# A change to a kernel

A Trainium2 kernel in raw Bass. Each change is traced through the code before it is run; then its result is given, and at the end why.

## The inputs

From the reference program:

~~~python
kernel_name = 'mk_conv_seq_d4_conv_nhwc768_r4_d43897'
~~~

The reference program's inputs, by name, type and shape:

~~~text
x: float32 [4, 16, 16, 192]
L0_conv_norm1_scale: float32 [192]
L0_conv_norm1_bias: float32 [192]
L0_conv_qkv_w: float32 [192, 576]
L0_conv_qkv_b: float32 [576]
L0_conv_rel_pos_h: float32 [27, 16]
L0_conv_rel_pos_w: float32 [27, 16]
L0_conv_proj_w: float32 [192, 192]
L0_conv_proj_b: float32 [192]
L0_conv_norm2_scale: float32 [192]
L0_conv_norm2_bias: float32 [192]
L0_conv_fc1_w: float32 [192, 768]
L0_conv_fc1_b: float32 [768]
L0_conv_fc2_w: float32 [768, 192]
L0_conv_fc2_b: float32 [192]
L1_conv_w1: float32 [8, 24, 24, 2]
L1_conv_b1: float32 [8, 24, 2]
L1_conv_w2: float32 [8, 24, 24, 2]
L1_conv_b2: float32 [8, 24, 2]
L2_conv_ln1_w: float32 [192]
L2_conv_ln1_b: float32 [192]
L2_conv_qkv_w: float32 [192, 576]
L2_conv_qkv_b: float32 [576]
L2_conv_proj_w: float32 [192, 192]
L2_conv_proj_b: float32 [192]
L2_conv_rel_pos_h: float32 [27, 16]
L2_conv_rel_pos_w: float32 [27, 16]
L2_conv_ln2_w: float32 [192]
L2_conv_ln2_b: float32 [192]
L2_conv_fc1_w: float32 [192, 768]
L2_conv_fc1_b: float32 [768]
L2_conv_fc2_w: float32 [768, 192]
L2_conv_fc2_b: float32 [192]
L3_conv_w1: float32 [2, 8, 24, 24]
L3_conv_b1: float32 [2, 8, 24]
L3_conv_w2: float32 [2, 8, 24, 24]
L3_conv_b2: float32 [2, 8, 24]
~~~

## The kernel

This version passes the check below. Parts that the changes do not touch are left out, as marked.

~~~python
from contextlib import ExitStack
import numpy as np
import concourse.bass as bass
from concourse import mybir
F32 = mybir.dt.float32
ALU = mybir.AluOpType
ACT = mybir.ActivationFunctionType
AX = mybir.AxisListType.X
IMAGES, SIDE, CH = 4, 16, 192
WIN = 14
EDGE = SIDE - WIN
PLACES = SIDE * SIDE
TOKENS = IMAGES * PLACES
TILES = TOKENS // 128
HALF = CH // 2
# ... lines 16 to 19 left out
HEADS, HD = 12, 16
SLOTS = HEADS // 4
GROUP = 2 * HD
# ... lines 23 to 25 left out
MAIN_KEYS = WIN * WIN
MAX_ROW, PAD_ROW, ONE_ROW = 2 * WIN, 2 * WIN + 1, GROUP - 1
SIDE_REAL = IMAGES * WIN * EDGE
CORNER = EDGE * EDGE
EDGE_REAL = SIDE_REAL + 2 * CORNER
# ... lines 31 to 33 left out
UNITS = 2 * SLOTS
PER_GROUP = 3
PAD_BLOCKS = UNITS * 4
BIG = 1e30
HALF_COLS = SIDE // 2 + 1
MODES = SIDE * HALF_COLS
MCHUNK = MODES // 2
FULL = 128
LEFT = MODES - FULL
LEFT_AT = IMAGES * FULL
OUT_ORDER = (1, 3, 0, 2)
LAMBDA = 0.01
EPS = (1e-6, 1e-5)
# ... lines 47 to 49 left out
FOLD = HALF + 1
# ... lines 51 to 54 left out
VALUE_HALF = (0, 1, 0)
OTHER_HALF = [(n + HD) % GROUP for n in range(GROUP)]
# ... lines 57 to 62 left out
    for at in range(n):
# ... lines 64 to 77 left out
        for at, (b, r, w) in enumerate(real):
# ... lines 79 to 82 left out
def _edge_codes():
    asking, asked = np.zeros((32, 2, 2, EDGE_REAL), np.float32), np.zeros((32, 2, 2, EDGE_KEYS), np.float32)
    for kind in range(2):
        rows = HD * (1 - kind) + np.arange(WINDOWS)
        for e, real in enumerate(_edge_places()):
            for at, (b, r, w) in enumerate(real):
                one = rows[IMAGES + b % 2 if r >= WIN and w >= WIN else b]
                asking[one, kind, e, at] = 1.0
                asked[rows, kind, e, at] = -BIG
                asked[one, kind, e, at] = 0.0
# ... lines 93 to 104 stand in the diff
    return slice(at, at + QUART)
def _read(r):
    return slice(SHIFT * (1 - r), SHIFT * (1 - r) + QUART)
def _by_modes(table, left):
    out = np.zeros((128, 2 + IMAGES, PLACES))
    out[:, 0:2] = table[:, :FULL].transpose(1, 0, 2)
    for b, rows in enumerate(left):
        for (part, k), (sign, src) in rows.items():
# ... lines 113 to 115 left out
def constants():
# ... lines 117 to 131 left out
    inverse = _by_modes(np.fft.irfft2(spec, s=(SIDE, SIDE), norm="ortho").reshape(2, MODES, PLACES),
# ... lines 133 to 143 left out
    for half in range(2):
# ... lines 145 to 168 left out
def taken_out(j):
    who = PROJ[j][3]
    return who, sum(2 if p[:2] in (("c", 0), ("c", 2)) else 1 for p in PROJ[:j + 1] if p[3] == who)
def queries_out(j):
    who, count = taken_out(j)
    return who, count - 1
def produced(j):
    return sum(4 if p[0] in ("rel_h", "rel_w") else 1 for p in PROJ[:j + 1])
def job(kind, group, part):
# ... lines 178 to 190 stand in the diff
    return u // 2
def queries(b):
    return MAIN_KEYS if b < EDGES else EDGE_REAL
def key_tiles(b):
    return 2 if b < EDGES else PER_GROUP
def steps_of_group(n):
    return 2 * key_tiles(GROUPS[n][1])
# ... lines 198 to 202 left out
def quarter(steps, q):
    return range(-(-steps * q // 4), -(-steps * (q + 1) // 4))
# ... lines 205 to 211 left out
def edge_row(l, step):
    names = list(ROW_STEPS)
    return l * sum(ROW_STEPS.values()) + sum(ROW_STEPS[n] for n in names[:names.index(step) + 1])
def stats_taken(g):
    return 9 * g + 4
def means_taken(g):
    return 9 * g + 8
def variances_taken(g):
# ... lines 220 to 235 stand in the diff
    pass
def build(nc, t, out):
    ctx = ExitStack()
    with ctx:
        def sb(name, shape):
            return ctx.enter_context(nc.sbuf_tensor(name, shape, F32))
        def sem(name):
            return ctx.enter_context(nc.semaphore(name))
        m = Named()
        m.banks = ctx.enter_context(nc.psum_tensor("banks", [128, 8, 512], F32))
        m.bank = [m.banks[:, i] for i in range(8)]
# ... lines 247 to 266 left out
        m.log = sb("log_of_sums", [128, 2, PER_GROUP * 128])
        m.recip = sb("recip", [128, 2, PER_GROUP * 128])
        m.inverse = sb("inverse_sums", [128, 2, PER_GROUP * 128])
        m.part = sb("divided_part", [128, 2, PER_GROUP * 128])
# ... lines 271 to 282 left out
        m.q, at = carve(att, 0, 128, SLOTS, TOKENS)
        m.r, at = carve(att, at, 128, SLOTS, TOKENS)
        m.k, at = carve(att, at, 128, 2, TOKENS)
        m.oT, _ = carve(att, at, 128, 2, TOKENS)
        m.qw, _ = carve(att, at, 128, SLOTS, TOKENS)
        m.hidT, _ = carve(arena, 0, 128, HID_TILES, TOKENS)
        m.probsT, _ = carve(arena, 0, 128, P_RING, 4, 2 * MAIN_KEYS)
        m.xf, at = carve(arena, 0, 128, 2, 2, IMAGES * MODES)
        m.o2, at = carve(arena, at, 128, 2, IMAGES, CH)
        m.o2_left, at = carve(arena, at, 128, CH)
        m.clip1, at = carve(arena, at, 128, 2, 2 * CH)
        m.o1, at = carve(arena, at, 128, 2, 2, IMAGES * MODES)
        m.mix, at = carve(arena, 0, 128, IMAGES, 2, 2, FOLD)
        m.ef, at = carve(arena, at, 128, 2, 2, 2, FOLD)
        m.hpart, at = carve(arena, at, 128, 2, 2 * MODES)
        m.z, at = carve(arena, at, 128, 2, IMAGES, MODES)
        m.an, at = carve(arena, at, 128, 2, IMAGES * MODES)
        m.ak, at = carve(arena, at, 128, 2, IMAGES * MODES)
        qflat = att
        m.o1n, at = carve(qflat, 0, 128, 2, 2, IMAGES * MODES)
        m.o2k, at = carve(qflat, at, 128, 2, IMAGES * MODES)
        m.s, at = carve(qflat, at, 128, 2, IMAGES * MODES)
        m.clip3, at = carve(qflat, at, 128, 2, IMAGES * MODES)
        m.hs, at = carve(qflat, at, 128, 2, IMAGES * MODES)
        m.hef, at = carve(qflat, at, 128, 2, 2, MODES)
        m.gb, at = carve(qflat, at, 128, 2, IMAGES, CH)
        m.gb_left, at = carve(qflat, at, 128, CH)
        m.folded, at = carve(qflat, at, 128, IMAGES, 2, 2, FOLD)
# ... lines 311 to 367 left out
        A = [attention_sems(0), attention_sems(1)]
# ... lines 369 to 381 left out
        def inner(ap):
            return raster(ap)[:, :, 0:WIN, 0:WIN]
        def pieces(ap, e):
            wide = raster(ap)
            if e == 0:
                return wide[:, 0:2, :, WIN:SIDE], wide[:, 2:4, 0:WIN, WIN:SIDE]
            return wide[:, 0:2, WIN:SIDE, 0:WIN], wide[:, 2:4, WIN:SIDE, :]
        def in_pieces(ap, e):
            first = 2 * SIDE * EDGE if e == 0 else 2 * WIN * EDGE
            rows = (SIDE, WIN) if e == 0 else (EDGE, EDGE)
            return [ap[:, at].rearrange("k (b r w) -> k b r w", b=2, r=r) for at, r in zip((slice(0, first), slice(first, EDGE_REAL)), rows)]
        def by_columns(ap):
            return ap.rearrange("k (b w r) -> k b w r", b=2, r=SIDE)
        def row(j):
            return slice(GROUP * j, GROUP * (j + 1))
# ... lines 397 to 409 left out
        def key_rows(b):
            return slice(0, 128 if b < EDGES else EDGE_KEYS)
        def values_of(n, j, tile):
            slot, b = GROUPS[n]
            at = 2 * b + tile
            if b == EDGES:
                slot, e = divmod(units(n)[tile], 2)
                at = TILES + e
            lo = V_BLOCK[slot] + GROUP * j
# ... lines 419 to 424 stand in the diff
        def v_values(tile, rows=slice(None)):
            wide = m.v[rows, tile, 0:SLOTS * V_STEP].rearrange("k (s n) -> k s n", s=SLOTS)
            return wide[:, :, 0:4 * GROUP].rearrange("k s (h c) -> k s h c", c=GROUP)[:, :, :, 0:HD]
# ... lines 428 to 445 left out
        def max_rows_of(n, block):
# ... lines 447 to 451 left out
            dst = m.r[MAX_ROW::GROUP, slot, PLACES * b:PLACES * (b + 1)].rearrange("j (a q) -> j a q", a=2)[:, :, lo:lo + 32]
# ... lines 453 to 549 left out
        def _(pool):
            pool.memset(m.v[:, TILES:TILES + 2, :], 0.0).then_inc(v_ones_set, 1)
            pool.wait_ge(v_ones_set, 1)
            for slot in range(SLOTS):
                pool.memset(v_part(slot, 1 - VALUE_HALF[slot]), 1.0).then_inc(v_ones_set, 1)
            pool.memset(m.v[:, 0:TILES, 8 * GROUP:2 * V_STEP], 0.0).then_inc(v_ones_set, 1)
            pool.memset(m.v[:, 0:TILES, 2 * V_STEP + 4 * GROUP:], 0.0).then_inc(v_ones_set, 1)
            pool.memset(m.edgeR[:, :, EDGE_REAL:], 0.0)
            def attention(l, x_ready):
                s, wl = A[l], w[l]
                pool.wait_ge(s.proj_in.dve, taken_out(job("rel_w", SIDE // 2 - 1, 0))[1])
                for e in range(2):
                    for slot in range(SLOTS):
                        for to, of in zip(in_pieces(m.edgeR[:, 2 * slot + e], e), pieces(m.r[:, slot], e)):
                            ins = pool.tensor_copy(to, of)
                    ins.then_inc(edge_rows, 1)
# ... lines 566 to 568 left out
                def edge(slot):
# ... lines 570 to 578 left out
                            pool.tensor_scalar(to, of, c["slot_cols"][:, SLOTS + slot:SLOTS + slot + 1], None, ALU.mult)
                    bias, own = wl["vecs"][:, 13 + slot:14 + slot], m.edgeK[:, 2 * slot:2 * slot + 2]
                    pool.tensor_copy(own[:, :, EDGE_REAL:], bias.unsqueeze(2).broadcast_to([128, 2, PADS])).then_inc(s.edge_inputs, 1)
                    pool.wait_ge(s.edge_inputs, edge_masked(slot))
                    pool.tensor_tensor(own, own, c["key_codes"][:, kind], ALU.add).then_inc(s.edge_inputs, 1)
                def shift_pads():
                    pool.wait_ge(edge_rows, edge_row(l, "largest"))
                    rel = m.edgeT[:, :, 0:2 * WIN].rearrange("k n (d i) -> k n d i", d=2)
                    for part, at in enumerate((slice(0, EDGE), slice(EDGE, WIN))):
                        least = m.padmax[:, :, :, part].unsqueeze(3).broadcast_to([128, PAD_BLOCKS, 2, at.stop - at.start])
                        pool.tensor_tensor(m.padexp[:, :, :, at], rel[:, :, :, at], least, ALU.subtract).then_inc(edge_rows, 1)
                def pad_rows():
# ... lines 591 to 598 stand in the diff
                    pool.wait_ge(s.inverses_moved, n + 1)
# ... lines 600 to 641 stand in the diff
                        b = n - 2
                        x_ready(pool, b)
                        pool.wait_ge(s.bias_scaled, 2)
                        pool.tensor_tensor(m.xb[:, b], m.x[:, b], wl["rows"][:, 0:1].broadcast_to([128, 2, CH]), ALU.add)\
# ... lines 646 to 653 left out
            pool.tensor_scalar(f1.w1[:, 2], f1.w1[:, 1], -1.0, None, ALU.mult).then_inc(weights_mixed, 1)
            lower, upper = slice(0, 64), slice(64, 128)
            pool.tensor_tensor(f3.mix1[:, 0], f3.w[:, 0], f3.w[:, 1], ALU.add).then_inc(half_set, 1)
# ... lines 657 to 662 left out
            pool.tensor_scalar(imag, imag, -1.0, None, ALU.mult).then_inc(weights_mixed, 1)
# ... lines 664 to 666 left out
            pool.tensor_tensor(f3.mix_nk[upper], f3.pairs[upper, 0], f3.pairs[upper, 1], ALU.add).then_inc(half_set, 1)
            pool.wait_ge(half_set, 6)
            pool.tensor_tensor(f3.mix_k[lower], f3.pairs[lower, 0], f3.pairs[lower, 1], ALU.add).then_inc(half_set, 1)
            pool.wait_ge(half_set, 7)
            for mixed in (f3.mix1, f3.mix_k, f3.mix_diag, f3.mix_nk):
                pool.tensor_scalar(mixed[:], mixed[:], 0.5, None, ALU.mult).then_inc(weights_mixed, 1)
            pool.wait_ge(weights_mixed, 6)
            pool.wait_ge(ident_loaded, 16)
            pool.tensor_tensor(f3.mix_diag[:], f3.mix_diag[:], c["ident"][:, :].unsqueeze(1).broadcast_to([128, 2, 128]), ALU.add).then_inc(weights_mixed, 1)
            for n, side in enumerate((-LAMBDA, LAMBDA)):
                pool.tensor_scalar(f3.bounds[:, n], f3.b[:, 6:8], -1.0, side, ALU.mult, ALU.add).then_inc(weights_mixed, 1)
            attention(1, lambda eng, b: eng.wait_ge(S1.inv.dve, b + 1))
        @block.tensor
        def _(pe):
# ... lines 681 to 692 left out
            def out_project(s, wl, b):
                pe.wait_ge(s.weighed, attended(OUT_AT[b] - 1))
                for tile in range(2):
                    for part in range(2):
                        at = PLACES * b + 128 * tile
                        last = mm(m.bank[out_bank(b)][:, CH * tile:CH * (tile + 1)], m.oT[:, part, at:at + 128], wl["proj"][:, part],
                                  start=part == 0, stop=part == 1)
                last.then_inc(s.out_proj.pe, 1)
# ... lines 701 to 757 left out
            def score(l, h, steps):
# ... lines 759 to 777 left out
                for step in steps:
                    with_rel = step % 2
                    for j in heads:
# ... lines 781 to 795 left out
                        ins = mm(o, asking, asked, start=not with_rel, stop=bool(with_rel))
                        if step == steps_of(h) - 1:
                            ins.then_inc(s.scores, 1)
            def steps_of(h):
                return steps_of_group(h // 2) if in_pairs(h) else 2
            def turn(l, n, pair, steps):
                s = A[l]
                slot, b = GROUPS[n]
                heads = range(4) if pair is None else range(2 * pair, 2 * pair + 2)
                cols = queries(b)
                if 0 in steps:
                    if n == 0:
                        pe.wait_ge(s.bias_scaled, 2)
                    elif pair == 0:
# ... lines 810 to 817 stand in the diff
                    tile, with_rel = divmod(step, 2)
                    for j in heads:
                        last = mm(m.bank[4 + j][key_rows(b), cols * tile:cols * (tile + 1)], keys_of(n, j, tile)[with_rel],
                                  queries_of(n, j, tile)[with_rel], start=not with_rel, stop=bool(with_rel))
                        if step == steps_of_group(n) - 1:
                            last.then_inc(s.turned[j // 2], 1)
# ... lines 824 to 843 stand in the diff
                s, wl = A[l], w[l]
                if l == 0:
                    pe.wait_ge(ones_set, 1)
                    for _ in range(WARM_UPS):
                        mm(m.bank[7][:, 0:2 * MAIN_KEYS], m.probsT[:, 0, 0, 0:128], m.probsT[:, 0, 0, :], start=True, stop=True)
# ... lines 849 to 862 left out
                for part in range(2):
                    last = mm(m.bank[2][:, 0:CH], wl["vecs"][:, 16 + part:17 + part].broadcast_to([128, 128]), wl["proj"][:, part],
                              start=part == 0, stop=part == 1)
                last.then_inc(s.out_proj.pe, 1)
                score(l, 2 * FIRST, range(steps_of(2 * FIRST)))
# ... lines 868 to 896 stand in the diff
                    if not short:
                        if j in (0, HID_TILES):
                            pe.wait_ge(s.ln[1].act, g + 1)
# ... lines 900 to 905 left out
                    ins = mm(m.bank[j % 8][:, :], wl["fc1"][rows, half, 128 * hid:128 * (hid + 1)], m.yT[rows, half, 512 * g:512 * (g + 1)],
                             start=not short, stop=short)
                    if short:
                        ins.then_inc(s.fc1.pe, 1)
# ... lines 910 to 916 left out
                for b in range(IMAGES):
                    pe.wait_ge(s.fc1.act, HID_TILES * (b // 2 + 1))
                    for tile in range(2):
                        at = PLACES * b + 128 * tile
                        for hid in range(HID_TILES):
                            last = mm(m.bank[4 + b][:, CH * tile:CH * (tile + 1)], m.hidT[:, hid, at:at + 128], wl["fc2"][:, hid],
                                      start=hid == 0, stop=hid == HID_TILES - 1)
                    last.then_inc(s.fc2.pe, 1)
            def spectral1():
                pe.wait_ge(spectral_loaded, 16 * SPECTRAL_LOADS)
                for j in range(8):
# ... lines 928 to 934 left out
                    last.then_inc(S1.fwd.pe, 1)
# ... lines 936 to 973 left out
                            last = mm(m.bank[4 + b][:, CH * tile:CH * (tile + 1)], c["inverse"][:, row, 128 * tile:128 * (tile + 1)], o2,
                                      start=n == 0, stop=n == 2)
# ... lines 976 to 1078 left out
        def _(act):
# ... lines 1080 to 1082 left out
            def root(ln, g):
# ... lines 1084 to 1087 left out
                run(m.rstd[:, own], m.std[:, own], ACT.Exp, scale=-0.5).then_inc(ln.std, 1)
                if shared(ln, g):
                    act.wait_ge(ln.rstd, g + 1)
                    for i in (4 * g + 2, 4 * g + 3):
                        run(m.xn[:, i], m.x[:, i // 2, i % 2], ACT.Identity, scale=m.rstd[:, i:i + 1], bias=m.shift[:, i:i + 1]).then_inc(ln.std, 1)
            def take_norm(wl, ln, bank0, col, g):
                act.wait_ge(ln.pe, 2 * g + 1)
                run(m.yT[:, 0, 512 * g:512 * (g + 1)], m.bank[bank0 + 2 * g][:, :], ACT.Identity,
                    scale=wl["vecs"][:, col:col + 1], bias=wl["vecs"][:, col + 2:col + 3]).then_inc(ln.act, 1)
            def attention(l):
                s, wl = A[l], w[l]
# ... lines 1099 to 1105 left out
                for j, (kind, g, part, who) in enumerate(PROJ):
# ... lines 1107 to 1110 left out
                    if kind == "c":
                        for slot in range(2):
                            cols = slice(512 * part, 512 * (part + 1))
                            by = c["slot_cols"][:, slot:slot + 1], m.q_bias[:, l, slot:slot + 1]
                            ins = run(m.q[:, slot, cols], bank[:, :], ACT.Identity, scale=by[0], bias=by[1])
                        ins.then_inc(s.proj_in.act, 1)
                        for slot in range(2):
                            by = c["slot_cols"][:, slot:slot + 1], m.q_bias[:, l, slot:slot + 1]
                            ins = run(by_columns(m.qw[:, slot, cols]), bank[:, :].rearrange("k (b r w) -> k b w r", b=2, r=SIDE), ACT.Identity,
                                      scale=by[0], bias=by[1])
                    elif kind == "rel_h":
                        ins = run(m.r[:, :, :].rearrange("k s (b r w) -> k r (s b) w", b=IMAGES, r=SIDE)[:, 2 * g:2 * g + 2],
                                  bank[:, 0:2 * 192].rearrange("k (r n w) -> k r n w", r=2, w=SIDE), ACT.Identity, bias=c["slot_cols"][:, 2 * SLOTS:2 * SLOTS + 1])
                    elif kind == "v":
                        for tile in range(2):
                            ins = run(v_values(2 * g + tile), bank[:, CH * tile:CH * (tile + 1)].rearrange("k (s h c) -> k s h c", s=SLOTS, c=HD), ACT.Copy)
                    ins.then_inc(s.proj_in.act, 1)
                def take_weighed(n):
# ... lines 1129 to 1154 stand in the diff
                    act.dma_start(*max_rows_of(0, block)).then_inc(s.max_rows[0], 16)
                for n, (slot, b) in enumerate(GROUPS):
                    cols, keys = key_tiles(b) * queries(b), key_rows(b)
                    for pair in range(2):
                        act.wait_ge(s.turned[pair], 2 * (n + 1))
                        if pair == 0 and n >= P_RING:
# ... lines 1161 to 1176 stand in the diff
                invert(N_GROUPS - 1)
                root(s.ln[1], 0)
                take_norm(wl, s.ln[1], 4, 9, 0)
                root(s.ln[1], 1)
                load_table(ACT.Gelu)
                for j in range(2 * HID_TILES):
                    g, hid = divmod(j, HID_TILES)
                    if j == 3:
                        take_norm(wl, s.ln[1], 4, 9, 1)
# ... lines 1186 to 1188 left out
            def spectral1():
                for j in range(0, 8, 2):
# ... lines 1191 to 1195 left out
                    run(left, src[:, :, FULL:MODES], ACT.Copy, scale=1.0 / SIDE).then_inc(S1.fwd.act, 1)
                for j in range(0, 8, 2):
# ... lines 1198 to 1200 left out
                    run(m.o1[:, half, 0, cols], m.bank[4 + j % 4][:, 0:cols.stop - cols.start], ACT.Relu,
                        bias=f1.b1[:, 2 * half:2 * half + 1]).then_inc(S1.mlp1.act, 1)
            def spectral3():
# ... lines 1204 to 1209 left out
                run(m.hpart[0:FOLD, 0, :], m.bank[0][0:FOLD, 0:2 * MODES], ACT.Copy).then_inc(S3.fwd.act, 1)
# ... lines 1211 to 1214 left out
                for g in range(2):
                    act.wait_ge(S3.chan.pe, 2 * g + 1)
                    run(m.ak[:, 0, 2 * MODES * g:2 * MODES * (g + 1)], m.bank[4 + 2 * g][:, 0:2 * MODES], ACT.Copy).then_inc(S3.chan.act, 1)
                for j in range(0, 8, 2):
                    half, g = j // 4, j // 2 % 2
                    act.wait_ge(S3.mlp1.pe, j + 1)
                    run(m.o1n[:, half, 0, 2 * MODES * g:2 * MODES * (g + 1)], m.bank[j % 4][:, 0:2 * MODES], ACT.Relu,
                        bias=f3.b[:, 2 * half:2 * half + 1]).then_inc(S3.mlp1.act, 1)
                for j in range(4):
                    half, g = divmod(j, 2)
                    act.wait_ge(S3.o2k.pe, j + 1)
                    run(m.o2k[:, half, 2 * MODES * g:2 * MODES * (g + 1)], m.bank[4 + j][:, 0:2 * MODES], ACT.Identity,
                        bias=f3.b[:, 4 + half:5 + half]).then_inc(S3.o2k.act, 1)
                even, odd = slice(0, HALF), slice(1, FOLD)
                def unfold(mix):
                    act.wait_ge(S3.back.pe, 3 + mix)
                    for part in range(2):
                        dst, src = m.gb[:, part, 2 * mix], m.bank[6 + mix][:, FOLD * part:FOLD * (part + 1)]
                        run(dst[:, 0:HALF], src[:, even], ACT.Copy)
                        ins = run(dst[:, HALF:CH], src[:, odd], ACT.Copy, scale=-1.0 if part else 1.0)
                    ins.then_inc(S3.back.act, 1)
                act.wait_ge(S3.back.pe, 1)
                run(m.hpart[:, 0, 0:2 * FOLD], m.bank[4][:, 0:2 * FOLD], ACT.Copy).then_inc(S3.back.act, 1)
# ... lines 1238 to 1240 left out
                run(m.gb_left[:, HALF:CH], m.bank[0][:, odd], ACT.Identity, scale=f3.b[:, 8:9], bias=f3.b[:, 9:10]).then_inc(S3.back.act, 1)
# ... lines 1242 to 1244 left out
            act.dma_start(c["slot_cols"][:], t["slot_cols"]).then_inc(columns_loaded, 16)
# ... lines 1246 to 1249 left out
            attention(1)
            spectral3()
        @block.vector
        def _(dve):
# ... lines 1254 to 1260 stand in the diff
                        dve.wait_ge(A[0].loaded["vecs"], 16 * 2)
                    dve.tensor_scalar(m.yT[:, 1, 512 * g:512 * (g + 1)], m.bank[bank0 + 2 * g + 1][:, :],
                                      wl["vecs"][:, col + 1:col + 2], wl["vecs"][:, col + 3:col + 4], ALU.mult, ALU.add).then_inc(ln.dve, 1)
                for g in range(2):
                    for b in (2 * g, 2 * g + 1):
                        if b == IMAGES - (2 if first else 1):
                            take_norm(0)
                        if b >= taken:
                            x_ready(b)
                            take_stats(ln, b)
                    dve.wait_ge(ln.stats, stats_taken(g))
                    for i in range(4 * g, 4 * g + 4):
                        dve.bn_aggr(m.meanvar[:, i], m.stats[:, i]).then_inc(ln.stats, 1)
                    dve.wait_ge(ln.stats, means_taken(g))
                    dve.tensor_scalar(m.var[:, 4 * g:4 * g + 4], m.meanvar[:, 4 * g:4 * g + 4, 1], eps, None, ALU.add).then_inc(ln.stats, 1)
                    dve.wait_ge(ln.std, rooted(g))
# ... lines 1277 to 1284 stand in the diff
                    if g == 0 and behind:
                        behind()
                take_norm(1)
            def attention(l, x_ready, meanwhile=None):
                s, wl = A[l], w[l]
                def first_input(b):
                    x_ready(b)
                    if b == 2:
                        dve.wait_ge(s.loaded["vecs"], 16 * 2)
                        dve.wait_ge(columns_loaded, 16)
                        dve.tensor_tensor(m.q_bias[:, l], wl["vecs"][:, 4:7], c["slot_cols"][:, 0:SLOTS], ALU.mult).then_inc(s.bias_scaled, 1)
                        dve.wait_ge(s.bias_scaled, 1)
                def add_output(b):
                    dve.wait_ge(s.out_proj.pe, b + 2)
                    dve.wait_ge(s.bias_added, b + 1)
                    dve.tensor_tensor(m.x[:, b], m.bank[out_bank(b)][:, 0:2 * CH].rearrange("k (t c) -> k t c", t=2), m.xb[:, b], ALU.add)\
                       .then_inc(s.out_proj.dve, 1)
                    dve.wait_ge(s.out_proj.dve, b + 1)
                normalise(wl, s.ln[0], first_input, EPS[l], 0, 0, behind=meanwhile, first=l == 0)
                def take_job(j):
# ... lines 1305 to 1307 left out
                    if kind == "c":
                        cols = slice(512 * part, 512 * (part + 1))
                        if g == 2:
                            by = c["slot_cols"][:, 2:3], m.q_bias[:, l, 2:3]
                            dve.tensor_scalar(m.q[:, 2, cols], bank[:, :], *by, ALU.mult, ALU.add).then_inc(s.proj_in.dve, 1)
                            dve.tensor_scalar(by_columns(m.qw[:, 2, cols]), bank[:, :].rearrange("k (b r w) -> k b w r", b=2, r=SIDE), *by,
                                              ALU.mult, ALU.add)
                        ins = dve.tensor_scalar(m.k[:, g - 1, cols], bank[:, :], wl["vecs"][:, 6 + g:7 + g], None, ALU.add)
                    else:
# ... lines 1317 to 1319 left out
                        ins = dve.tensor_tensor(at, bank[:, 0:2 * 192].rearrange("k (w n) -> k w n", w=2), at, ALU.add)
                    ins.then_inc(s.proj_in.dve, 1)
                def take_max(h):
                    n, part = divmod(h, 2)
                    slot, b = GROUPS[n]
                    at = m.negmax[:, n % 2]
                    dve.wait_ge(s.scores, scored(h))
                    if not in_pairs(h):
                        dve.tensor_reduce(at[:, 0:8].rearrange("k (j a) -> k a j", a=2)[:, part], m.banks[:, 4 * part:4 * part + 4, 0:MAIN_KEYS],
                                          AX, ALU.max, negate=True).then_inc(s.max, 1)
                    else:
                        rows, keys = (slice(0, 128), MAIN_KEYS) if b < EDGES else (slice(0, EDGE_REAL), EDGE_KEYS)
                        tiles = key_tiles(b)
                        dve.tensor_reduce(at[rows, 2 * tiles * part:2 * tiles * (part + 1)].rearrange("k (j a) -> k j a", a=tiles),
                                          m.banks[rows, 2 * part:2 * part + 2, 0:tiles * keys].rearrange("k j (a n) -> k j a n", a=tiles),
                                          AX, ALU.max, negate=True).then_inc(s.max, 1)
                    if part == 0:
                        return
                    if n >= M_RING:
                        ring, landed = max_landed(n - M_RING)
                        dve.wait_ge(s.max_rows[ring], landed)
                    if l == 0 and n == 0:
                        dve.wait_ge(ones_set, 2)
                    dve.wait_ge(s.max, h + 1)
                    dve.transpose(m.negmaxT[:, n % M_RING], at).then_inc(s.maxT, 1)
                def move_inverses(n):
                    ring = n % 2
# ... lines 1347 to 1354 stand in the diff
                def take_pad_max():
                    dve.wait_ge(edge_rows, edge_row(l, "turned"))
                    rel = m.edgeT[:, :, 0:2 * WIN].rearrange("k n (d i) -> k n d i", d=2)
                    for part, at in enumerate((slice(0, EDGE), slice(EDGE, WIN))):
                        dve.tensor_reduce(m.padmax[:, :, :, part], rel[:, :, :, at], AX, ALU.max).then_inc(edge_rows, 1)
                def sum_pads():
                    dve.wait_ge(edge_rows, edge_row(l, "raised"))
                    for part, at in enumerate((slice(0, EDGE), slice(EDGE, WIN))):
                        dve.tensor_reduce(m.padsum[:, :, :, part], m.padexp[:, :, :, at], AX, ALU.add).then_inc(edge_rows, 1)
                def log_pads():
                    dve.wait_ge(edge_rows, edge_row(l, "logged"))
                    dve.scalar_tensor_tensor(m.padlog[:], m.padmax[:], 4.0, m.padlog[:], ALU.mult, ALU.add).then_inc(edge_rows, 1)
# ... lines 1367 to 1372 left out
                for h in range(2 * FIRST):
                    take_max(h)
                dve.wait_ge(s.out_proj.pe, 1)
                dve.wait_ge(s.loaded["rows"], 16)
# ... lines 1377 to 1403 stand in the diff
                    dve.tensor_tensor(m.x[:, b], m.bank[4 + b][:, 0:2 * CH].rearrange("k (t c) -> k t c", t=2), m.xb[:, b], ALU.add)\
                       .then_inc(s.fc2.dve, 1)
                    if l == 1:
                        fold(b)
            def spectral1():
                for j in range(1, 8, 2):
# ... lines 1410 to 1414 left out
                    dve.tensor_scalar(left, src[:, :, FULL:MODES], 1.0 / SIDE, None, ALU.mult).then_inc(S1.fwd.dve, 1)
                for j in range(1, 8, 2):
# ... lines 1417 to 1419 left out
                    dve.tensor_scalar(m.o1[:, half, 1, cols], m.bank[4 + j % 4][:, 0:cols.stop - cols.start],
                                      f1.b1[:, 2 * half + 1:2 * half + 2], 0.0, ALU.add, ALU.max).then_inc(S1.mlp1.dve, 1)
# ... lines 1422 to 1535 left out
def _pair(blocks, half, r, at=0):
# ... lines 1537 to 1550 left out
        for at, v in ((0, g(s1)), (2, g(b1)), (9, g(s2)), (11, g(b2))):
# ... lines 1552 to 1555 left out
        for at, v in zip((4, 7, 6), chunks(qb, kb)):
            vecs[:, at] = v[0]
        vecs[:, 5], vecs[:, 8] = vecs[:, 4], vecs[:, 6]
        for slot in range(SLOTS):
# ... lines 1560 to 1569 left out
        cols = np.ascontiguousarray(g("fc1_b").reshape(HID_TILES, 128).T)
# ... lines 1571 to 1580 left out
    both = [(half, r) for half in range(2) for r in range(2)]
# ... lines 1582 to 1587 left out
    for half, r in both:
# ... lines 1589 to 1618 left out
~~~

## The check

Each version is built for the chip and then run in the instruction-level simulator with its race detector on. The run must end, and the outputs must be finite and agree with the reference within bounds. A version can fail by a data race, a semaphore race, a deadlock, NaN or inf, wrong values, a read of memory that it has not written, or a refusal by the build. The simulator fills memory that was never written with NaN and refuses most reads of bytes that still belong to an earlier tile.

## Change 1, to the kernel above

~~~diff
--- before.py
+++ after.py
@@ -93,12 +93,14 @@
             asked[rows[:IMAGES], kind, e, EDGE_REAL + 1 - e] = -BIG
     return np.tile(asking, (4, 1, 1, 1)), np.tile(asked, (4, 1, 1, 1))
 def _slot_columns():
-    out = np.zeros((GROUP, 2 * SLOTS + 1), np.float32)
+    out = np.zeros((GROUP, 2 * SLOTS + 3), np.float32)
     for slot in range(SLOTS):
         rows = slice(HD, GROUP) if slot == 1 else slice(0, HD)
         out[rows, slot] = HD ** -0.5
         out[rows, SLOTS + slot] = 1.0
     out[ONE_ROW, 2 * SLOTS] = 1.0
+    for half in range(2):
+        out[HD * half:HD * (half + 1), 2 * SLOTS + 1 + half] = -BIG
     return np.tile(out, (4, 1))
 def _group(half, r):
     at = HALF * half + QUART * r
@@ -178,13 +180,15 @@
     return [p[:3] for p in PROJ].index((kind, group, part))
 EDGES = IMAGES
 GROUPS = [(slot, b) for slot in range(2) for b in range(IMAGES)]
-GROUPS += [(third, EDGES) for third in range(UNITS // PER_GROUP)]
-GROUPS += [(SLOTS - 1, b) for b in range(IMAGES)]
+GROUPS += [(SLOTS - 1, 0)] + [(third, EDGES) for third in range(UNITS // PER_GROUP)]
+GROUPS += [(SLOTS - 1, b) for b in range(1, IMAGES)]
 N_GROUPS = len(GROUPS)
 AHEAD = 2
 P_RING = 2
 M_RING = 3
-OUT_AT = {b: GROUPS.index((SLOTS - 1, b)) + 1 for b in range(IMAGES)}
+OUT_AT = {b: 1 + max(GROUPS.index((SLOTS - 1, b)), N_GROUPS - IMAGES) for b in range(IMAGES)}
+WEIGHED_AT = 2 * MAIN_KEYS
+HALF_KEYS = MAIN_KEYS // 2
 def units(n):
     return range(PER_GROUP * GROUPS[n][0], PER_GROUP * (GROUPS[n][0] + 1))
 def unit_slot(u):
@@ -220,16 +224,14 @@
     return 9 * g + 9
 def out_bank(b):
     return b if b < 2 else 4 + b
-def weighed_in(n):
-    return {N_GROUPS - 4: 0, N_GROUPS - 3: 2, N_GROUPS - 2: 3, N_GROUPS - 1: 7}.get(n, 4)
-def last_scored(n):
-    return n + AHEAD + 1 == N_GROUPS
+def has_score(n):
+    return n + AHEAD < N_GROUPS
 def inverted(n):
     return n + 1
 def attended(n):
     return n + 1
 def divided(n):
-    return sum((1, 2, 0)[slot] if b < EDGES else 2 for slot, b in GROUPS[:n]) + 1
+    return sum(slot == 1 or b == EDGES for slot, b in GROUPS[:n]) + 1
 def max_landed(n):
     return n % M_RING, 16 * 4 * (n // M_RING + 1)
 class Named:
@@ -419,6 +421,19 @@
             return m.v[key_rows(b), at, lo:lo + GROUP]
         def by_units(ap):
             return ap.rearrange("k (u q) -> k u q", u=PER_GROUP)[:, :, 0:EDGE_REAL]
+        def weighed(n):
+            if GROUPS[n][1] == EDGES:
+                return m.banks[:, 3:3 + PER_GROUP, WEIGHED_AT:WEIGHED_AT + EDGE_REAL]
+            return m.banks[:, 4:6, WEIGHED_AT:WEIGHED_AT + HALF_KEYS]
+        def in_parts(ap, n):
+            if GROUPS[n][1] == EDGES:
+                return by_units(ap)
+            return ap[:, 0:MAIN_KEYS].rearrange("k (a q) -> k a q", a=2)
+        def value_parts(n):
+            if GROUPS[n][1] < EDGES:
+                return [(VALUE_HALF[GROUPS[n][0]], slice(0, 2))]
+            own = [[at for at, u in enumerate(units(n)) if VALUE_HALF[unit_slot(u)] == half] for half in range(2)]
+            return [(half, slice(at[0], at[-1] + 1)) for half, at in enumerate(own)]
         def v_part(slot, half, tiles=slice(None), rows=slice(None)):
             heads = m.v[rows, tiles, V_BLOCK[slot]:V_BLOCK[slot] + 4 * GROUP].rearrange("k t (h c) -> k t h c", c=GROUP)
             return heads[:, :, :, HD * half:HD * (half + 1)]
@@ -591,8 +606,6 @@
                     pool.wait_ge(edge_rows, edge_row(l, "scaled"))
                     for n, (part_h, part_w) in enumerate(((0, 1), (1, 0), (1, 1))):
                         pool.tensor_tensor(m.edgeT[:, :, PAD_ROW + n], m.padlog[:, :, 0, part_h], m.padlog[:, :, 1, part_w], ALU.add).then_inc(edge_rows, 1)
-                def masked(slot):
-                    return c["slot_cols"][:, SLOTS + slot:SLOTS + slot + 1]
                 def divide(n):
                     slot, b = GROUPS[n]
                     ring = n % 2
@@ -600,42 +613,38 @@
                     if b == EDGES:
                         divide_edges(n, ring)
                         return
-                    dst, shape = inner(m.oT[:, slot // 2])[:, b], lambda ap: ap[:, 0:MAIN_KEYS].rearrange("k (r w) -> k r w", r=WIN)
-                    o, part = shape(m.o[:, ring]), shape(m.part[:, ring])
-                    if slot == 2:
-                        pool.tensor_tensor(dst, o, shape(m.inverse[:, ring]), ALU.mult).then_inc(s.weighed, 1)
+                    to, shape = inner(m.oT[:, slot // 2])[:, b], lambda ap: ap[:, 0:MAIN_KEYS].rearrange("k (r w) -> k r w", r=WIN)
+                    o, part, inverse = shape(m.o[:, ring]), shape(m.part[:, ring]), shape(m.inverse[:, ring])
+                    if slot != 1:
+                        pool.tensor_tensor(to, o, inverse, ALU.mult).then_inc(s.weighed, 1)
                         return
-                    pool.tensor_tensor(part, o, shape(m.inverse[:, ring]), ALU.mult).then_inc(s.divided, 1)
+                    pool.tensor_tensor(part, o, inverse, ALU.mult).then_inc(s.divided, 1)
                     pool.wait_ge(s.divided, divided(n))
-                    if slot == 0:
-                        pool.tensor_scalar(dst, part, masked(slot), None, ALU.mult).then_inc(s.weighed, 1)
-                        return
-                    pool.tensor_scalar(part, part, masked(slot), None, ALU.mult).then_inc(s.divided, 1)
-                    pool.wait_ge(s.divided, divided(n) + 1)
-                    pool.tensor_tensor(dst, dst, part, ALU.add).then_inc(s.weighed, 1)
+                    pool.tensor_tensor(to, to, part, ALU.add).then_inc(s.weighed, 1)
                 def divide_edges(n, ring):
                     o, part, inverse = by_units(m.o[:, ring]), by_units(m.part[:, ring]), by_units(m.inverse[:, ring])
-                    pool.tensor_tensor(part, o, inverse, ALU.mult).then_inc(s.divided, 1)
-                    pool.wait_ge(s.divided, divided(n))
                     for at, u in enumerate(units(n)):
                         slot, e = divmod(u, 2)
                         if slot == 1:
-                            ins = pool.tensor_scalar(part[:, at], part[:, at], masked(slot), None, ALU.mult)
+                            added = at, e
+                            pool.tensor_tensor(part[:, at], o[:, at], inverse[:, at], ALU.mult)
                             continue
-                        for to, of in zip(pieces(m.oT[:, slot // 2], e), in_pieces(part[:, at], e)):
-                            ins = pool.tensor_scalar(to, of, masked(slot), None, ALU.mult)
+                        for to, of, by in zip(pieces(m.oT[:, slot // 2], e), in_pieces(o[:, at], e), in_pieces(inverse[:, at], e)):
+                            ins = pool.tensor_tensor(to, of, by, ALU.mult)
                     ins.then_inc(s.divided, 1)
-                    pool.wait_ge(s.divided, divided(n) + 1)
-                    at, u = [(at, u) for at, u in enumerate(units(n)) if unit_slot(u) == 1][0]
-                    for to, of in zip(pieces(m.oT[:, 0], u % 2), in_pieces(part[:, at], u % 2)):
+                    pool.wait_ge(s.divided, divided(n))
+                    at, e = added
+                    for to, of in zip(pieces(m.oT[:, 0], e), in_pieces(part[:, at], e)):
                         ins = pool.tensor_tensor(to, to, of, ALU.add)
                     ins.then_inc(s.weighed, 1)
                 edge(0)
-                shift_pads()
                 edge(1)
-                pad_rows()
                 for n in range(N_GROUPS):
                     divide(n)
+                    if n == 0:
+                        shift_pads()
+                    elif n == 3:
+                        pad_rows()
                     if n == 1:
                         edge(2)
                     elif 2 <= n < 2 + IMAGES:
@@ -810,8 +819,6 @@
                         pe.wait_ge(s.probs, 4 * n - 2)
                     else:
                         pe.wait_ge(s.probs, 4 * n)
-                    if n >= 2:
-                        pe.wait_ge(s.pv_out, min(n - 1, N_GROUPS - 4))
                     at, landed = max_landed(n)
                     pe.wait_ge(s.max_rows[at], landed)
                 for step in steps:
@@ -824,20 +831,19 @@
             def weigh(l, n):
                 s = A[l]
                 slot, b = GROUPS[n]
-                if weighed_in(n) == 4:
-                    pe.wait_ge(s.probs, 4 * (n + 1) + 1)
-                else:
-                    pe.wait_ge(s.probs, 4 * (n + 1))
-                    pe.wait_ge(s.max, 2 * N_GROUPS - 1 if weighed_in(n) == 0 else 2 * N_GROUPS)
+                pe.wait_ge(s.probs, 4 * (n + 1))
+                if n > 0:
+                    pe.wait_ge(s.pv_out, n)
                 cols = queries(b)
                 if b == EDGES:
                     pe.wait_ge(s.v_moved, 16 * EDGE_ROWS)
+                parts = [slice(0, cols)] if b == EDGES else [slice(0, HALF_KEYS), slice(HALF_KEYS, cols)]
                 for tile in range(key_tiles(b)):
-                    out_at = slice(0, cols) if b < EDGES else slice(128 * tile, 128 * tile + cols)
                     for j in range(4):
-                        last = mm(m.bank[weighed_in(n)][row(j), out_at], values_of(n, j, tile),
-                                  m.probsT[key_rows(b), n % P_RING, j, cols * tile:cols * (tile + 1)],
-                                  start=b == EDGES or tile == 0, stop=b == EDGES or tile == 1)
+                        for part, own in enumerate(parts):
+                            to = weighed(n)[row(j), tile if b == EDGES else part]
+                            last = mm(to, values_of(n, j, tile), m.probsT[key_rows(b), n % P_RING, j, cols * tile + own.start:cols * tile + own.stop],
+                                      start=b == EDGES or tile == 0, stop=b == EDGES or tile == 1)
                         if tile == key_tiles(b) - 1:
                             last.then_inc(s.pv, 1)
             def attention(l):
@@ -868,29 +874,26 @@
                 pe.wait_ge(v_ones_set, 1 + SLOTS)
                 wait_for(pe, s.proj_in, *taken_out(job("v", IMAGES - 1, 0)))
                 for n in range(N_GROUPS):
-                    if n + AHEAD < N_GROUPS:
-                        h = 2 * (n + AHEAD) + 1
-                        for q in range(4):
-                            turn(l, n, 0, quarter(steps_of_group(n), q))
-                            score(l, h, quarter(steps_of(h), q))
-                        for q in range(4):
-                            turn(l, n, 1, quarter(steps_of_group(n), q))
-                            if n + AHEAD + 1 < N_GROUPS:
-                                score(l, h + 1, quarter(steps_of(h + 1), q))
-                            if q == (3 if last_scored(n) else 1) and n > 0:
-                                weigh(l, n - 1)
-                    else:
+                    if not has_score(n):
                         turn(l, n, None, range(steps_of_group(n)))
                         weigh(l, n - 1)
-                    for b in range(2):
-                        if n == OUT_AT[b] + 1:
-                            if b == 0:
-                                pe.wait_ge(s.pv_out, N_GROUPS - 3)
-                            out_project(s, wl, b)
+                        continue
+                    h = 2 * (n + AHEAD) + 1
+                    for q in range(4):
+                        turn(l, n, 0, quarter(steps_of_group(n), q))
+                        score(l, h, quarter(steps_of(h), q))
+                    for q in range(4):
+                        turn(l, n, 1, quarter(steps_of_group(n), q))
+                        if n + AHEAD + 1 < N_GROUPS:
+                            score(l, h + 1, quarter(steps_of(h + 1), q))
+                    if n > 0:
+                        weigh(l, n - 1)
+                out_project(s, wl, 0)
                 weigh(l, N_GROUPS - 1)
+                out_project(s, wl, 1)
                 out_project(s, wl, 2)
+                pe.wait_ge(s.pv_out, N_GROUPS)
                 turn_norm(s.ln[1], 4, 0)
-                pe.wait_ge(s.pv_out, N_GROUPS)
                 out_project(s, wl, IMAGES - 1)
                 def fc1(j, short):
                     g, hid = divmod(j, HID_TILES)
@@ -1129,26 +1132,19 @@
                     act.wait_ge(s.pv, 4 * (n + 1))
                     if n >= 2:
                         act.wait_ge(s.weighed, attended(n - 2))
-                    to, of, log = m.o[:, n % 2], m.bank[weighed_in(n)], m.log[:, n % 2]
-                    slot, b = GROUPS[n]
-                    if b < EDGES:
-                        run(to[:, 0:MAIN_KEYS], of[:, 0:MAIN_KEYS], ACT.Copy)
-                        take_logs(log[:, 0:MAIN_KEYS], of[:, 0:MAIN_KEYS], VALUE_HALF[slot]).then_inc(s.pv_out, 1)
-                        return
-                    run(by_units(to), by_units(of[:, 0:PER_GROUP * 128]), ACT.Copy)
-                    for half in range(2):
-                        own = [at for at, u in enumerate(units(n)) if VALUE_HALF[unit_slot(u)] == half]
-                        at = slice(own[0], own[-1] + 1)
-                        ins = take_logs(by_units(log)[:, at], by_units(of[:, 0:PER_GROUP * 128])[:, at], half)
+                    run(in_parts(m.o[:, n % 2], n), weighed(n), ACT.Copy)
+                    for half, at in value_parts(n):
+                        ins = run(in_parts(m.log[:, n % 2], n)[:, at], weighed(n)[:, at], ACT.Ln,
+                                  scale=c["slot_cols"][:, SLOTS + 1 - half:SLOTS + 2 - half], bias=c["slot_cols"][:, SLOTS + half:SLOTS + half + 1])
                     ins.then_inc(s.pv_out, 1)
-                def take_logs(to, sums, half):
-                    return run(to, sums, ACT.Ln, scale=c["slot_cols"][:, SLOTS + 1 - half:SLOTS + 2 - half], bias=c["slot_cols"][:, SLOTS + half:SLOTS + half + 1])
                 def invert(n):
                     act.wait_ge(s.pv_out, n + 1)
                     if n >= 2:
                         act.wait_ge(s.inverses_moved, n - 1)
-                    at = (lambda ap: ap[:, 0:MAIN_KEYS]) if GROUPS[n][1] < EDGES else by_units
-                    run(at(m.recip[:, n % 2]), at(m.log[:, n % 2]), ACT.Exp, scale=-1.0).then_inc(s.inverted, 1)
+                    for half, at in value_parts(n):
+                        ins = run(in_parts(m.recip[:, n % 2], n)[:, at], in_parts(m.log[:, n % 2], n)[:, at], ACT.Exp, scale=-1.0,
+                                  bias=c["slot_cols"][:, 2 * SLOTS + 1 + half:2 * SLOTS + 2 + half])
+                    ins.then_inc(s.inverted, 1)
                 act.wait_ge(s.maxT, 1)
                 act.wait_ge(edge_rows, edge_row(l, "right_copied"))
                 for block in range(2):
@@ -1161,16 +1157,16 @@
                             act.wait_ge(s.pv, 4 * (n - P_RING + 1))
                         for j in (2 * pair, 2 * pair + 1):
                             run(m.probsT[keys, n % P_RING, j, 0:cols], m.bank[4 + j][keys, 0:cols], ACT.Exp).then_inc(s.probs, 1)
-                            if n > 0 and j == 2 and not last_scored(n):
+                            if j == 0 and 2 <= n <= N_GROUPS - 2:
+                                invert(n - 2)
+                            elif j == 2 and not has_score(n):
                                 invert(n - 1)
-                        if n > 0 and pair == last_scored(n):
+                        if n > 0 and pair == has_score(n):
                             take_weighed(n - 1)
-                            if pair == 1:
-                                invert(n - 1)
-                    if n == 1:
+                    if n == 3:
                         act.wait_ge(edge_rows, edge_row(l, "shifted"))
                         run(m.padexp[:], m.padexp[:], ACT.Exp, scale=4.0).then_inc(edge_rows, 1)
-                    elif n == 2:
+                    elif n == 4:
                         act.wait_ge(edge_rows, edge_row(l, "summed"))
                         run(m.padlog[:], m.padsum[:], ACT.Ln).then_inc(edge_rows, 1)
                 take_weighed(N_GROUPS - 1)
@@ -1254,7 +1250,7 @@
             def take_stats(ln, b):
                 for tile in range(2):
                     dve.bn_stats(m.stats[:, 2 * b + tile], m.x[:, b, tile]).then_inc(ln.stats, 1)
-            def normalise(wl, ln, x_ready, eps, bank0, col, taken=0, between=None, behind=None, first=False):
+            def normalise(wl, ln, x_ready, eps, bank0, col, taken=0, behind=None, first=False):
                 def take_norm(g):
                     dve.wait_ge(ln.pe, 2 * g + 2)
                     if first and g == 0:
@@ -1277,8 +1273,6 @@
                     if shared(ln, g):
                         own = slice(4 * g + 2, 4 * g + 4)
                         dve.scalar_tensor_tensor(m.shift[:, own], m.meanvar[:, own, 0], -1.0, m.rstd[:, own], ALU.mult, ALU.mult).then_inc(ln.rstd, 1)
-                    if g == 0 and between:
-                        between()
                     for i in range(4 * g, 4 * g + (2 if shared(ln, g) else 4)):
                         dve.tensor_scalar(m.xn[:, i], m.x[:, i // 2, i % 2], m.meanvar[:, i, 0:1], m.rstd[:, i:i + 1],
                                           ALU.subtract, ALU.mult).then_inc(ln.done, 1)
@@ -1347,8 +1341,7 @@
                     dve.wait_ge(s.inverted, inverted(n))
                     if n >= 2:
                         dve.wait_ge(s.weighed, attended(n - 2))
-                    at = (lambda ap: ap[:, 0:MAIN_KEYS]) if GROUPS[n][1] < EDGES else by_units
-                    dve.stream_shuffle(at(m.inverse[:, ring]), at(m.recip[:, ring]), OTHER_HALF).then_inc(s.inverses_moved, 1)
+                    dve.stream_shuffle(in_parts(m.inverse[:, ring], n), in_parts(m.recip[:, ring], n), OTHER_HALF).then_inc(s.inverses_moved, 1)
                 def turn_rows():
                     dve.wait_ge(edge_rows, edge_row(l, "low_copied"))
                     dve.transpose(m.edgeT[:].rearrange("k n c -> k (n c)"), m.edgeR[:].rearrange("k u q -> k (u q)")).then_inc(edge_rows, 1)
@@ -1377,27 +1370,30 @@
                 dve.tensor_tensor(wl["rows"][:, 0], m.bank[2][:, 0:CH], wl["rows"][:, 0], ALU.add).then_inc(s.bias_scaled, 1)
                 take_max(2 * FIRST)
                 for n in range(N_GROUPS):
-                    if n == 4:
+                    if has_score(n):
+                        take_max(2 * (n + AHEAD) + 1)
+                    if 2 <= n <= N_GROUPS - 2:
+                        move_inverses(n - 2)
+                    if n == 6:
                         turn_rows_back()
-                    if n + AHEAD < N_GROUPS:
-                        take_max(2 * (n + AHEAD) + 1)
-                        if n == 0:
-                            turn_rows()
-                            take_pad_max()
-                        elif n == 2:
-                            sum_pads()
-                        elif n == 3:
-                            log_pads()
-                        if n >= 2:
-                            move_inverses(n - 2)
                     if n + AHEAD + 1 < N_GROUPS:
                         take_max(2 * (n + AHEAD + 1))
-                    else:
+                    if n == 1:
+                        turn_rows()
+                    elif n == 2:
+                        take_pad_max()
+                    elif n == 4:
+                        sum_pads()
+                    elif n == 5:
+                        log_pads()
+                    if not has_score(n):
                         move_inverses(n - 1)
-                    if n > OUT_AT[0]:
-                        add_output(n - OUT_AT[0] - 1)
-                        take_stats(s.ln[1], n - OUT_AT[0] - 1)
-                normalise(wl, s.ln[1], add_output, EPS[l], 4, 9, taken=2, between=lambda: move_inverses(N_GROUPS - 1))
+                for b in range(2):
+                    add_output(b)
+                    take_stats(s.ln[1], b)
+                    if b == 0:
+                        move_inverses(N_GROUPS - 1)
+                normalise(wl, s.ln[1], add_output, EPS[l], 4, 9, taken=2)
                 for b in range(IMAGES):
                     dve.wait_ge(s.fc2.pe, b + 1)
                     dve.wait_ge(s.bias_added, IMAGES + b + 1)
~~~

### Trace

1. The hunks, in order.
- `_slot_columns`: two new columns, 7 and 8, holding -BIG on one 16-row half each.
- `GROUPS`: (2,0) moves to index 8 and the edge groups to 9 and 10. `OUT_AT`, `WEIGHED_AT` = 392 and `HALF_KEYS` = 98 are set here.
- `weighed_in` and `last_scored` go, `has_score` comes, and `divided` is recounted.
- `weighed`: PSUM views of columns 392 and up, in banks 4-5 (main) or 3-5 (edge); `in_parts` and `value_parts` are added beside it.
- Pool: `divide` and `divide_edges` lose the masks; `shift_pads` and `pad_rows` move into the loop.
- PE: `turn` drops its `pv_out` wait. `weigh` gets new targets and waits, and the attention loop is reordered.
- ACT: `take_weighed` and `invert` go by parts, with a new order of `invert`, `padexp` and `padlog`.
- DVE: `between` removed, `move_inverses` takes the new views, pad steps are shifted and the tail is reordered.

2. Sizes. MAIN_KEYS = 196. EDGE_REAL = 4·14·2 + 2·4 = 120, and 392 + 120 = 512 columns, exactly one bank. The main form ends at 392 + 98 = 490. Turned scores take 0:392 (main) or 0:360 (edge). No bytes overlap, and each matmul stays in one bank.

3. Do `start` flags wipe open sums? In `weigh`, each (bank, 32-row quadrant) has one main group: `part` picks the bank and `row(j)` the quadrant. Tile 0 starts and tile 1 adds, and no `turn` or `score` is issued between. The PSUM page of the Trainium skill says `first_mm` clears a bank's bits over the quadrants written, not its data. A later `turn` start in bank 4 therefore leaves finished sums alone. Closed.

4. Are the masks replaced rightly? Slot 0 has values in rows 0:16 and sums in 16:32. Ln gives 0 on the value rows and log(sum) on the others. Exp with column 7 as bias gives exp(-1e30) = 0 on rows 0:16 and 1/sum on 16:32. `OTHER_HALF` swaps them, so `o * inverse` is the quotient on 0:16 and 0 on 16:32. Slot 1 uses column 8 symmetrically. Edge group 9 has units 0,1,2 (slots 0,0,1), giving parts 0:2 and 2:3. Group 10 has units 3,4,5 (slots 1,2,2), giving half 0 as 1:3 and half 1 as 0:1. The values are right.

5. Does the new order deadlock? At n=2, ACT runs exp j=0, `invert(0)`, and DVE then runs `move_inverses(0)`. Pool runs `divide(0)`, then `shift_pads`, which needs `take_pad_max` at DVE n=2, after that move. ACT waits for "shifted" only at the end of n=3. DVE sums at n=4, ACT logs at n=4, DVE scales at n=5. Pool's `pad_rows` follows `divide(3)`, whose inverse moves at DVE n=5. `turn_rows_back` at n=6 precedes `take_max(18)`, the first edge score. No cycle in the printed lines.

6. The tail. At n=12 ACT does j0, `invert(10)`, j1, `take_weighed(11)`, j2, `invert(11)`, j3. At n=13 it does `take_weighed(12)` and `invert(12)`, then afterwards `take_weighed(13)` and `invert(13)`. `OUT_AT` is 11, 12, 13, 14. `out_project(0)` waits for weighed 11, which includes both edge groups. `weigh(13)` waits for `pv_out` 13, met by `take_weighed(12)`. DVE moves 13 after `add_output(0)`, before `out_project(3)` needs it. It drains.

7. Count of `divided`. A slot 1 group adds one and an edge group adds one. Before n=9 the sum is 4, so `divided(9)` = 5; before n=10 it is 5, giving 6. Numbers agree.

8. Which instruction carries the edge increment? For n=9 the loop runs:
- at=0, u=0, slot 0: `ins = pool.tensor_tensor(to, of, by, ALU.mult)` for both pieces.
- at=1, u=1, slot 0: `ins` becomes the second piece of this unit.
- at=2, u=2, slot 1: `pool.tensor_tensor(part[:, at], o[:, at], inverse[:, at], ALU.mult)` then `continue`, with no assignment to `ins`.
Then `ins.then_inc(s.divided, 1)` attaches to unit 1's second multiply, which was issued before the write of `part[:, 2]`. The old branch assigned `ins =` there, so the last write carried the increment.

9. Does anything else order that write with its reader? `pool.wait_ge(s.divided, divided(n))` passes at 5 once unit 1's multiply is done. The next instructions are `pool.tensor_tensor(to, to, of, ALU.add)` with `of` from `part[:, 2]`. The producer bears no semaphore and no other wait stands between. Is queue order enough? The GPSIMD page says completion gates only what waits on the instruction's semaphore, and demands a wait where a different core wrote the data. Here each core reads its own partitions, so stale bytes on silicon are not established by that text. The kernel nevertheless waits after every dependent Pool write (`divided` in slot 1, for example), and this read-after-write has no completion edge, which is what a race detector looks for. For n=10 the slot 1 unit is first, and a later instruction carries the increment, so that group is covered by in-order completion.

10. Bank sharing. For a main group, `weigh(n-1)` waits only for probs 4n and `pv_out` n-1, and writes banks 4 and 5. ACT may at that time run exp j=0 or j=1 of group n on banks 4 and 5, released by `turned[0]`. The old wait, `4 * (n + 1) + 1`, held until exp j=0 had ended. Likewise `turn(n+1, 0)` needs only probs 4n+2 and its `max_rows` count, and writes banks 4 and 5, while `take_weighed(n-1)`, issued after exp j=3, reads them. The `pv_out` wait that kept them apart is gone. For edge groups, bank 3 is shared with DVE's `take_max` too. Columns are disjoint, but the PSUM page of the Trainium skill states that a TensorE write and a ScalarE read in one bank and quadrant collide even on disjoint columns. This is a second unordered pair, present from n=1 on.

11. Weighing. Arithmetic, counts and progress hold. Two ordering faults stand: the bank sharing of step 10, met earliest if the check follows banks, and the uncovered write of `part[:, 2]` in group 9, which stands on every schedule by byte address. Both are accesses that nothing orders, so the forecast is a data race.

Verdict before the run: it fails with a data race (chance of passing: 7 in 100).

### Result

The version failed with a data race.

~~~text
PsumBankConflict: PSUM bank conflict (core 0): PE WRITE(banks) and the earlier Activation READ(banks) both use PSUM bank 4, partitions 0-31, and nothing orders them: the earlier instruction is Activation instruction #45 and engine PE is only synchronized with Activation instructions through #44.
Prior Instruction I-3353 : ACT Activation wait:S[turned0_0]>=4 out=[dt.float32@arena_set+1568:[[8192, 128], [1, 392]]] in=[dt.float32@banks_set+2048:[[4096, 128], [1, 392]], 0, 1, 0] func=ActivationFunctionType.Exp  update:S[probs0]++1
Current Instruction I-946 :  PE Matmult wait:S[probs0]>=4 out=[dt.float32@banks_set+2440:[[4096, 32], [1, 98]]] in=[dt.float32@arena_set:[[8192, 128], [1, 98]], dt.float32@v_and_ones_set:[[4320, 128], [1, 32]]] start_tensor_calc=True stop_tensor_calc=False tile_size=(128, 32) tile_position=(0, 0) 
~~~

## Trying a fix

Step 10's pair: column 2440 is bank 4's `WEIGHED_AT`; `probs0>=4` is `weigh(0)`'s wait, `turned0_0>=4` marks group 1's j=0 exp, Activation #45, past #44. Repair: two more exps, `pv_out` before `turn`, `s.max` for edge bank 3, and step 9's increment.

~~~diff
--- before.py
+++ after.py
@@ -628,5 +628,5 @@
                         if slot == 1:
                             added = at, e
-                            pool.tensor_tensor(part[:, at], o[:, at], inverse[:, at], ALU.mult)
+                            ins = pool.tensor_tensor(part[:, at], o[:, at], inverse[:, at], ALU.mult)
                             continue
                         for to, of, by in zip(pieces(m.oT[:, slot // 2], e), in_pieces(o[:, at], e), in_pieces(inverse[:, at], e)):
@@ -820,4 +820,6 @@
                     else:
                         pe.wait_ge(s.probs, 4 * n)
+                    if n >= 2:
+                        pe.wait_ge(s.pv_out, n - 1)
                     at, landed = max_landed(n)
                     pe.wait_ge(s.max_rows[at], landed)
@@ -832,5 +834,5 @@
                 s = A[l]
                 slot, b = GROUPS[n]
-                pe.wait_ge(s.probs, 4 * (n + 1))
+                pe.wait_ge(s.probs, min(4 * (n + 1) + 2, 4 * N_GROUPS))
                 if n > 0:
                     pe.wait_ge(s.pv_out, n)
@@ -838,4 +840,5 @@
                 if b == EDGES:
                     pe.wait_ge(s.v_moved, 16 * EDGE_ROWS)
+                    pe.wait_ge(s.max, 2 * (n + AHEAD + 2))
                 parts = [slice(0, cols)] if b == EDGES else [slice(0, HALF_KEYS), slice(HALF_KEYS, cols)]
                 for tile in range(key_tiles(b)):
~~~

`weigh(m)` now follows exps j=0 and j=1 of group m+1, which ACT runs before `take_weighed(m)`; the last group is capped at 56. `turn(n)` follows `take_weighed(n-2)`, which also frees bank 3 for score 27. Edge groups 9 and 10 wait for maxima 26 and 28, both scored earlier. Group 9's last Pool write carries the increment. No cycle appears; left-out score waits and pad counts remain the main risk. Chance of passing: 83 in 100.

The patched version passed the check.

The pass confirms that the four hunks together leave no unordered pair that the check sees; no hunk was tested alone, so no run proves the `pv_out` wait in `turn`, the `s.max` wait or the `ins =` line needed, and the patched version was not run on a chip. In the code's numbering from 0, the `s.max` counts 26 and 28 stand for `take_max(25)` and `take_max(27)`. The patch cures the fault by real semaphore order. It gives up the overlap of `weigh` with the next group's exps j=0 and j=1, and of `turn` with `take_weighed`.

## Why change 1 failed

The deciding rule, in the message and on the PSUM page of the Trainium skill alike, goes by bank and quadrant, so disjoint columns do not help. Before the change, all but the last four groups were weighed in bank 4 alone, and one exponential past the group's own four covered it. Change 1 cut the wait to the group's own four, so it covered none of the next group's exponentials; with bank 5 added, two are needed. On a chip an overlap raises `PSUM_COLLISION`, and colliding reads mostly return wrong data.

The trace in hindsight. Step 10 decided it, with the pair the message names. Its second pair, `turn` against `take_weighed`, was not reached in the failing run, nor was its bank 3 remark, nor the write of `part[:, 2]` in steps 8 and 9. The patched version orders all three, but no run showed any of them failing by itself. The values in step 4 and the progress in steps 5 and 6 were unsettled when the check stopped. The patched version keeps that arithmetic and the order in which each engine issues its work, with waits added and one increment moved, and its pass bears those steps out.

To carry over. When a change moves matmul output into spare columns of a PSUM bank that another engine still reads or writes, check the semaphore order by bank and 32-partition quadrant, and recompute whether a loosened wait still covers the last access of another engine to each bank written.
